# A change to a kernel

A Trainium2 kernel in raw Bass. Each change is traced through the code before it is run; then its result is given, and at the end why.

## The inputs

From the reference program:

~~~python
kernel_name = 'mk_adj_resnorm_d2_adj_r2_55b89d'
~~~

The reference program's inputs, by name, type and shape:

~~~text
x: float32 [8, 1024, 384]
adj: float32 [8, 1024, 1024]
L0_gnn_wq: float32 [384, 384]
L0_gnn_bq: float32 [384]
L0_gnn_wk: float32 [384, 384]
L0_gnn_bk: float32 [384]
L0_gnn_wv: float32 [384, 384]
L0_gnn_bv: float32 [384]
L0_gnn_wo: float32 [384, 384]
L0_gnn_bo: float32 [384]
L0_gnn_w1: float32 [384, 1536]
L0_gnn_b1: float32 [1536]
L0_gnn_w2: float32 [1536, 384]
L0_gnn_b2: float32 [384]
L0_gnn_alpha1: float32 [384]
L0_gnn_gamma1: float32 [384]
L0_gnn_alpha2: float32 [384]
L0_gnn_gamma2: float32 [384]
L1_gnn_Wq: float32 [384, 384]
L1_gnn_bq: float32 [384]
L1_gnn_Wk: float32 [384, 384]
L1_gnn_bk: float32 [384]
L1_gnn_Wv: float32 [384, 384]
L1_gnn_bv: float32 [384]
L1_gnn_beta: float32 []
~~~

## The kernel

This version passes the check below. Parts that the changes do not touch are left out, as marked.

~~~python
from contextlib import ExitStack
import concourse.bass as bass
from concourse import mybir
F32 = mybir.dt.float32
F32R = mybir.dt.float32r
ALU = mybir.AluOpType
ACT = mybir.ActivationFunctionType
P = 128
B, N, D = 8, 1024, 384
FF = 1536
QT = N // P
KT = D // P
CH = 512
NC = N // CH
TPC = CH // P
FT = FF // P
HEADS = (8, 12)
HD = (D // HEADS[0], D // HEADS[1])
GROUP = (2, 4)
VCOL = (64, 32)
RMS_EPS, LN_EPS = 1e-6, 1e-5
MASKED = -9e15
BIG = 3.0e38
STEPS = [QT * h for h in HEADS]
STEP0 = [0, STEPS[0]]
NSTEP = sum(STEPS)
GROUPS = [STEPS[l] // GROUP[l] for l in (0, 1)]
GROUP0 = [0, GROUPS[0]]
NGROUP = sum(GROUPS)
XT_UNITS, QK_UNITS, V_UNITS = KT * NC, KT * 2 * NC, QT
PROJ = XT_UNITS + QK_UNITS + V_UNITS
SPLIT = XT_UNITS + QK_UNITS
TR = 2 * NC * KT
HU = NC * FT
ROOTS = 4 * QT
LN_LAG = 6
def head_pieces(layer, m):
    hd, out, d = HD[layer], [], m * P
    while d < (m + 1) * P:
        n = min(hd - d % hd, (m + 1) * P - d)
        out.append((d - m * P, d // hd, d % hd, n))
        d += n
    return out
def stack_copies(layer, is_k):
    if layer == 0:
        return [(0, 1, 0), (0, 1, 48), (1, 2, 0), (1, 2, 48)] if is_k else [(0, 0, 0), (1, 0, 48)]
    return [(0, 1, 0), (0, 1, 32), (1, 1, 64)] if is_k else [(0, 0, 0), (1, 0, 32), (0, 0, 64)]
def stack_dmas(layer, m, is_k):
    return len(head_pieces(layer, m)) * len(stack_copies(layer, is_k))
def staged(layer, m, is_k):
    n = sum(stack_dmas(0, i, is_k) for i in range(KT)) if layer else 0
    return n + sum(stack_dmas(layer, i, is_k) for i in range(m + 1))
def gnn_kernel(nc, x, adj, wq0, bq0, wk0, bk0, wv0, bv0, wo, bo, w1, b1, w2, b2, al1, ga1, al2, ga2,
               wq1, bq1, wk1, bk1, wv1, bv1, beta, out):
    with ExitStack() as ctx:
        def sb(name, shape, dt=F32, at=ctx):
            return at.enter_context(nc.sbuf_tensor(name, shape, dt))
        def sem(name):
            return ctx.enter_context(nc.semaphore(name))
        def dram(name, shape):
            return nc.dram_tensor(name, shape, F32, kind="Internal").ap()
# ... lines 62 to 65 left out
        X = sb("X", [P, QT, D])
        O = sb("O", [P, QT, D])
        V = sb("V", [P, QT, D])
# ... lines 69 to 74 left out
        betac, powc, epsr, epsl = (small[:, 4 * KT + FT + i:4 * KT + FT + i + 1] for i in range(4))
        ident = sb("ident", [P, P])
        nmax = sb("nmax", [P, QT, HEADS[1]])
        rsum = sb("rsum", [P, QT, HEADS[1]])
        OT = sb("OT", [P, 2, P])
# ... lines 80 to 85 left out
        stg = sb("stg", [P, 2, 2, N], F32R, proj)
        xT = sb("xT", [P, 2, KT, N], F32R, proj)
        wqk = sb("wqk", [P, 4, 2 * KT * P], F32R, proj)
        wv = sb("wv", [P, 2, KT, D], F32R, proj)
        proj.close()
        attn = ExitStack()
        A = sb("A", [P, 3, N], at=attn)
        maskt = sb("maskt", [P, N], at=attn)
        PT = sb("PT", [P, 8, QT, P], at=attn)
        T = sb("T", [P, 3, N], at=attn)
        attn.close()
        ffn = ExitStack()
        hT = sb("hT", [P, 2, 2, CH], F32R, ffn)
        hs = sb("hs", [P, 2, CH], at=ffn)
        sq = sb("sq", [P, D], at=ffn)
        x1T = sb("x1T", [P, NC, 2, KT, CH], F32R, ffn)
# ... lines 102 to 104 left out
        ps = ctx.enter_context(nc.psum_tensor("ps", [P, 8, CH], F32))
        def f32(ap):
            return ap.bitcast(F32)
# ... lines 108 to 118 left out
        wqk_in = [sem(f"wqk_in{i}") for i in range(4)]
        wv_in = sem("wv_in")
        proj_ready = sem("proj_ready")
        proj_hi = sem("proj_hi")
        proj_done = sem("proj_done")
        stg_out = [sem("stg_out_q"), sem("stg_out_k")]
        adj_in = [sem(f"adj_in{i}") for i in range(3)]
        mask_step = sem("mask_step")
        mask_ready = sem("mask_ready")
        scores_ready = sem("scores_ready")
        sum_ready = sem("sum_ready")
        exp_ready = sem("exp_ready")
        pt_ready = sem("pt_ready")
        pt_evacA = sem("pt_evacA")
        pt_evacB = sem("pt_evacB")
        pv_ready = sem("pv_ready")
        ot_evac = sem("ot_evac")
        ob_ready = sem("ob_ready")
        recip_ready = sem("recip_ready")
        norm_done = sem("norm_done")
# ... lines 139 to 168 left out
        def rows(w):
            return w.rearrange("(k p) n -> p k n", p=P)
        PIECES = []
# ... lines 172 to 181 left out
        NP_ = len(PIECES)
        PW = 2 * KT * D
        def split_view(i, part):
            s = arena[:, (i % 3) * PW:(i % 3 + 1) * PW]
            kind = PIECES[i][3]
            if kind == "cols":
                return s.rearrange("p (m h k c) -> p h k m c", m=KT, h=2, k=KT)[:, part]
            if kind == "rows":
                return s.rearrange("p (h k n) -> p h k n", h=2, k=KT)[:, part]
            return s.rearrange("p (f h n) -> p h f n", f=KT, h=2)[:, part]
        def raw_view(i):
            v = raw[:, i % 3, :]
            if PIECES[i][3] == "cols":
                return v.rearrange("p (k m c) -> p k m c", k=KT, m=KT)
            return v.rearrange("p (k n) -> p k n", k=KT)
        def piece_outs(i):
            return len(PIECES[i][2])
        def outs_before(i):
            return sum(piece_outs(j) for j in range(i % 3, i + 1, 3))
        def stack(layer, block, h):
            c = (block * HEADS[layer] + h) * N
            return arena[0:96, c:c + N]
        def v_cols(layer, h):
            return slice(h * HD[layer], (h + 1) * HD[layer])
        def last_of_group(layer, s):
            return s < STEPS[layer] and s % GROUP[layer] == GROUP[layer] - 1
        def wait_alone(eng, sem_, value):
            eng.wait_ge(sem_, value)
            eng.sem_inc(waits_passed, 1)
        def first_weights(sp, l):
            for u in range(4):
                sp.dma_start(f32(wqk[:, u, :]), d_qk[l, u // 2, u % 2]).then_inc(wqk_in[u], 16)
            sp.dma_start(f32(wv[:]).rearrange("p h k n -> p (h k n)"), d_v[l]).then_inc(wv_in, 16)
        def store_and_next(sp, b, t):
            sp.wait_ge(out_ready, b * QT + t + 1)
            sp.dma_start(out[b, t * P:(t + 1) * P, :], O[:, t, :]).then_inc(out_done[t], 16)
            sp.wait_ge(x_free, b * QT + t + 1)
            nb = (b + 1) % B
            sp.dma_start(X[:, t, :], x[nb, t * P:(t + 1) * P, :]).then_inc(x_in[t], 16)
        def rms(link, b, idx, t, gain):
            nc.vector.wait_ge(rms_ready, b * 2 * QT + idx + 1)
            link(nc.vector.scalar_tensor_tensor(out=O[:, t, :], in0=O[:, t, :], scalar=stat[:, t, 2:3], in1=gain,
                                                op0=ALU.mult, op1=ALU.mult))
        def layer_stats(b, src, idx, t):
            nc.vector.bn_stats(stat[:, t, 4:10], src).then_inc(stats_step, 1)
            wait_alone(nc.vector, stats_step, b * 2 * QT + idx + 1)
            nc.vector.bn_aggr(stat[:, t, 10:12], stat[:, t, 4:10]).then_inc(var_ready, 1)
        def layer_norm(b, src, dst, idx, t):
            nc.vector.wait_ge(ln_ready, b * 2 * QT + idx + 1)
            return nc.vector.tensor_scalar(dst, src, stat[:, t, 10:11], stat[:, t, 12:13], ALU.subtract, ALU.mult)
        def inverse_root(pool, b, n, src, eps, dst):
            nc.gpsimd.tensor_tensor(src, src, eps, ALU.add).then_inc(root_step, 1)
            pool.wait_ge(root_step, b * ROOTS + n)
            return nc.gpsimd.tensor_tensor(dst, src, powc, ALU.pow)
        def feed_forward(b, link):
            dve = nc.vector
            def lo_tr(k, hi, lo):
                dve.wait_ge(tr_hi, b * TR + k + 1)
                dve.tensor_tensor(lo, ps[:, 4 + k % 2, :], f32(hi), ALU.subtract).then_inc(tr_lo, 1)
            for c in range(NC):
                for k in range(KT):
                    lo_tr(c * KT + k, oT[:, 0, k, :], oT[:, 1, k, :])
                for j in range(TPC):
                    t = c * TPC + j
                    dve.wait_ge(ao_ready, b * QT + t + 1)
                    dve.tensor_tensor(O[:, t, :], ps[:, 6 + t % 2, 0:D], X[:, t, :], ALU.add).then_inc(ao_read, 1)
                    dve.wait_ge(ao_read, b * QT + t + 1)
                    dve.tensor_tensor(O[:, t, :], O[:, t, :], bo_b, ALU.add).then_inc(res_ready, 1)
                for j in range(TPC):
                    t = c * TPC + j
                    rms(link, b, t, t, al1_b)
                    dve.tensor_tensor(O[:, t, :], O[:, t, :], ga1_b, ALU.add).then_inc(x1_ready, 1)
            for c in range(NC):
                for k in range(KT):
                    lo_tr(NC * KT + c * KT + k, x1T[:, c, 0, k, :], x1T[:, c, 1, k, :])
            def tail_sum(t):
                dve.wait_ge(pre2_ready, b * QT + t + 1)
                dve.wait_ge(y_step, b * HU + (t // TPC + 1) * FT)
                dve.tensor_tensor(O[:, t, :], ps[:, t % TPC, 0:D], O[:, t, :], ALU.add).then_inc(res_ready, 1)
            def tail_norms(t):
                rms(link, b, QT + t, t, al2_b)
                dve.wait_ge(pool_step, b * QT + t + 1)
                link(dve.tensor_tensor(O[:, t, :], O[:, t, :], X[:, t, :], ALU.add))
                layer_stats(b, O[:, t, :], t, t)
            def tail_end(t):
                layer_norm(b, O[:, t, :], X[:, t, :], t, t).then_inc(x_ready, 1)
            for k in range(HU):
                dve.wait_ge(silu_ready, b * HU + k + 1)
                dve.wait_ge(h_hi, b * HU + k + 1)
                dve.tensor_tensor(hT[:, k % 2, 1, :], hs[:, k % 2, :], f32(hT[:, k % 2, 0, :]), ALU.subtract
                                  ).then_inc(h_lo, 1)
                if k == FT:
                    for t in range(TPC):
                        tail_sum(t)
                if k >= FT + 3 and k - FT - 3 < TPC:
                    tail_norms(k - FT - 3)
                if k >= FT + 7 and k - FT - 7 < TPC:
                    tail_end(k - FT - 7)
            for t in range(TPC, QT):
                tail_sum(t)
            for t in range(TPC, QT):
                tail_norms(t)
            for t in range(TPC, QT):
                tail_end(t)
        def out_stats(b, link, t):
            dve = nc.vector
            dve.wait_ge(norm_done, b * NGROUP + GROUP0[1] + (t + 1) * (HEADS[1] // GROUP[1]))
            dve.tensor_tensor(O[:, t, :], O[:, t, :], X[:, t, :], ALU.add).then_inc(x_free, 1)
            dve.wait_ge(x_free, b * QT + t + 1)
            layer_stats(b, O[:, t, :], QT + t, t)
        def transposed_unit(pe, b, k, c, kt):
            if k >= 2:
                pe.wait_ge(tr_lo, b * TR + k - 1)
            for j in range(TPC):
                mm = pe.transpose(ps[:, 4 + k % 2, j * P:(j + 1) * P], O[:, c * TPC + j, kt * P:(kt + 1) * P], ident[:])
            mm.then_inc(tr_ready, 1)
        block = ctx.enter_context(nc.Block())
        @block.sync
        def _(sp):
# ... lines 301 to 316 left out
            with sp.Fori(0, B) as b:
                for l in (0, 1):
                    def load_qk(u):
                        m, is_k = u // 2, u % 2
                        sp.wait_ge(proj_ready, b * 2 * PROJ + l * PROJ + XT_UNITS + NC * (u - 3))
                        sp.dma_start(f32(wqk[:, u % 4, :]), d_qk[l, m, is_k]).then_inc(wqk_in[u % 4], 16)
                    def copy_stacks(u):
                        m, is_k = u // 2, u % 2
                        sp.wait_ge(proj_done, b * 2 * PROJ + l * PROJ + XT_UNITS + NC * (u + 1))
                        for row, h, off, n in head_pieces(l, m):
                            for part, blk, at in stack_copies(l, is_k):
                                dst = arena[at + off:at + off + n, (blk * HEADS[l] + h) * N:(blk * HEADS[l] + h + 1) * N]
                                sp.dma_start(f32(dst), f32(stg[row:row + n, is_k, part, :])).then_inc(stg_out[is_k], 16)
                    if l == 1:
                        sp.wait_ge(ao_ready, b * QT + QT)
                        first_weights(sp, l)
                    for u in range(6):
                        copy_stacks(u)
                        if u + 4 < 6:
                            load_qk(u + 4)
                    for q in range(2):
                        wait_alone(sp, stg_out[q], b * 16 * staged(1, KT - 1, q) + 16 * staged(l, KT - 1, q))
                    for t in range(QT):
                        if t >= 3:
                            sp.wait_ge(sum_ready, b * NSTEP + STEP0[l] + (t - 2) * HEADS[l])
                        sp.dma_start(A[:, t % 3, :], adj[b, t * P:(t + 1) * P, :]).then_inc(adj_in[t % 3], 16)
                        if l == 1 and t >= 3:
                            store_and_next(sp, b, t - 3)
                    if l == 0:
                        sp.wait_ge(scores_ready, b * NSTEP + STEPS[0])
                        for f in range(FT):
                            if f == 1:
                                wait_alone(sp, pt_ready, b * 2 * NSTEP + 2 * STEPS[0])
                                sp.wait_ge(pv_ready, b * NGROUP + GROUPS[0])
                                sp.dma_start(f32(wos[:]).rearrange("p h k n -> p (h k n)"), d_o).then_inc(wo_in, 16)
                            w = 2 * half
                            sp.dma_start(f32(arena[:, f * w:(f + 1) * w]), d_ff[f]).then_inc(ff_in[f], 16)
                    else:
                        wait_alone(sp, pt_ready, b * 2 * NSTEP + 2 * NSTEP)
                        sp.wait_ge(pv_ready, b * NGROUP + NGROUP)
                        first_weights(sp, 0)
                        for t in range(QT - 3, QT):
# ... lines 359 to 367 left out
        def _(pool):
            nc.gpsimd.memset(ident[:], 0.0).then_inc(ident_zero, 1)
            pool.wait_ge(ident_zero, 1)
            nc.gpsimd.affine_select(out=ident[:], in_=ident[:], compare_op=ALU.not_equal, fill=1.0, base=0,
                                    pattern=[[-1, P]], channel_multiplier=1).then_inc(consts_ready, 1)
            nc.gpsimd.memset(powc, -0.5).then_inc(pconst_ready, 1)
            nc.gpsimd.memset(epsr, RMS_EPS).then_inc(pconst_ready, 1)
            nc.gpsimd.memset(epsl, LN_EPS).then_inc(pconst_ready, 1)
            for i, r in enumerate((bo, b2, al1, ga1, al2, ga2)):
                pool.dma_start(rowsc[:, i, :], r.partition_broadcast(P)).then_inc(consts_in, 16)
            for i, r in enumerate((bv0, bv1)):
                pool.dma_start(bvb[:, i, :], r.partition_broadcast(P)).then_inc(consts_in, 16)
            for i, r in enumerate((bq0, bk0, bq1, bk1)):
                pool.dma_start(bqk[:, i // 2, i % 2, :], r.rearrange("(m p) -> p m", p=P),
                               allow_slow_non_contiguous=True).then_inc(bias_in, 16)
            pool.dma_start(b1c, b1.rearrange("(m p) -> p m", p=P), allow_slow_non_contiguous=True).then_inc(bias_in, 16)
            pool.dma_start(betac, beta.partition_broadcast(P)).then_inc(bias_in, 16)
            pool.wait_ge(consts_in, 16 * 8)
            pool.wait_ge(bias_in, 16 * 6)
            pool.wait_ge(pconst_ready, 3)
            with pool.Fori(0, B) as b:
                for t in range(QT):
                    pool.wait_ge(sq_ready, b * 2 * QT + t + 1)
                    inverse_root(pool, b, t + 1, stat[:, t, 0:1], epsr, stat[:, t, 2:3]).then_inc(rms_ready, 1)
                for t in range(QT):
                    pool.wait_ge(x1_ready, b * QT + t + 1)
                    nc.gpsimd.tensor_tensor(X[:, t, :], X[:, t, :], ga2_b, ALU.add).then_inc(pool_step, 1)
                for t in range(QT):
                    pool.wait_ge(tr_ready, b * TR + NC * KT + (t // TPC + 1) * KT)
                    nc.gpsimd.tensor_tensor(O[:, t, :], O[:, t, :], b2_b, ALU.add).then_inc(pre2_ready, 1)
                n = QT
                for c in range(NC):
                    for t in range(c * TPC, (c + 1) * TPC):
                        n += 1
                        pool.wait_ge(sq_ready, b * 2 * QT + QT + t + 1)
                        inverse_root(pool, b, n, stat[:, t, 0:1], epsr, stat[:, t, 2:3]).then_inc(rms_ready, 1)
                    for t in range(c * TPC, (c + 1) * TPC):
                        n += 1
                        pool.wait_ge(var_ready, b * 2 * QT + t + 1)
                        inverse_root(pool, b, n, stat[:, t, 11:12], epsl, stat[:, t, 12:13]).then_inc(ln_ready, 1)
                for t in range(QT + 3):
                    if t >= 3:
                        pool.wait_ge(var_ready, b * 2 * QT + QT + t - 2)
                        inverse_root(pool, b, 3 * QT + t - 2, stat[:, t - 3, 11:12], epsl,
                                     stat[:, t - 3, 12:13]).then_inc(ln_ready, 1)
                    if t >= QT:
                        continue
                    n = t // 3
                    per = [(QT + 2 - i) // 3 for i in range(3)]
                    if t == 0:
                        pool.wait_ge(stg_out[1], b * 16 * staged(1, KT - 1, 1) + 16 * staged(1, KT - 1, 1))
                    else:
                        pool.wait_ge(mask_ready, b * QT + t)
                    wait_alone(pool, adj_in[t % 3], b * 32 * per[t % 3] + 16 * (per[t % 3] + n + 1))
                    nc.gpsimd.tensor_scalar(maskt[:], A[:, t % 3, :], 0.0, MASKED, ALU.is_le, ALU.mult).then_inc(mask_step, 1)
                    wait_alone(pool, mask_step, b * 2 * QT + 2 * t + 1)
                    nc.gpsimd.tensor_scalar(A[:, t % 3, :], A[:, t % 3, :], betac[:, 0:1], None, ALU.mult).then_inc(mask_step, 1)
                    pool.wait_ge(mask_step, b * 2 * QT + 2 * t + 2)
                    nc.gpsimd.tensor_tensor(A[:, t % 3, :], A[:, t % 3, :], maskt[:], ALU.add).then_inc(mask_ready, 1)
        @block.scalar
        def _(act):
            act.wait_ge(bias_in, 16 * 6)
            for l in (0, 1):
                nc.scalar.mul(bqk[:, l, 0, :], bqk[:, l, 0, :], float(HD[l]) ** -0.5).then_inc(w_scaled, 1)
            scaled = 2
            for i in range(NP_):
                act.wait_ge(raw_in[i % 3], 16 * (i // 3 + 1))
                if PIECES[i][1] is not None:
                    nc.scalar.mul(raw[:, i % 3, :], raw[:, i % 3, :], PIECES[i][1]).then_inc(w_scaled, 1)
                    scaled += 1
                    act.wait_ge(w_scaled, scaled)
                if i >= 3:
                    act.wait_ge(split_out[i % 3], 16 * outs_before(i - 3))
                nc.scalar.copy(split_view(i, 0), raw_view(i)).then_inc(w_hi, 1)
            with act.Fori(0, B) as b:
                for l in (0, 1):
                    for u in range(SPLIT):
                        g = l * PROJ + u
                        act.wait_ge(proj_ready, b * 2 * PROJ + g + 1)
                        src = ps[:, g % 8, :]
                        if u < XT_UNITS:
                            k, c = u // NC, u % NC
                            nc.scalar.copy(xT[:, 0, k, c * CH:(c + 1) * CH], src).then_inc(proj_hi, 1)
                        else:
                            v = u - XT_UNITS
                            m, is_k, c = v // (2 * NC), v // NC % 2, v % NC
                            if c == 0 and m > 0:
                                act.wait_ge(stg_out[is_k], b * 16 * staged(1, KT - 1, is_k) + 16 * staged(l, m - 1, is_k))
                            nc.scalar.activation(stg[:, is_k, 0, c * CH:(c + 1) * CH], src, ACT.Identity,
                                                 bias=bqk[:, l, is_k, m:m + 1]).then_inc(proj_hi, 1)
                    n = STEPS[l]
                    for i in range(-2, n + 3):
                        if i >= 2 and last_of_group(l, i - 2):
                            g = (i - 2) // GROUP[l]
                            act.wait_ge(pv_ready, b * NGROUP + GROUP0[l] + g + 1)
                            if g >= 2:
                                act.wait_ge(ob_ready, b * NGROUP + GROUP0[l] + g - 1)
                            nc.scalar.copy(OT[:, g % 2, :], ps[:, 6, 0:P]).then_inc(ot_evac, 1)
                        if 0 <= i < n:
                            act.wait_ge(pt_ready, b * 2 * NSTEP + 2 * (STEP0[l] + i) + 1)
                            if i >= 8:
                                act.wait_ge(pv_ready, b * NGROUP + GROUP0[l] + (i - 8) // GROUP[l] + 1)
                            nc.scalar.copy(PT[:, i % 8, 0:4, :], ps[:, 4, :].rearrange("p (k q) -> p k q", k=4)
                                           ).then_inc(pt_evacA, 1)
                        s = i + 2
                        if s < n:
                            t, h = s // HEADS[l], s % HEADS[l]
                            act.wait_ge(sum_ready, b * NSTEP + STEP0[l] + s + 1)
                            nc.scalar.activation(T[:, s % 3, :], T[:, s % 3, :], ACT.Exp, bias=nmax[:, t, h:h + 1],
                                                 scale=-1.0, accum_out=rsum[:, t, h:h + 1]).then_inc(exp_ready, 1)
                    if l == 0:
                        def hi_tr(k, dst):
                            act.wait_ge(tr_ready, b * TR + k + 1)
                            nc.scalar.copy(dst, ps[:, 4 + k % 2, :]).then_inc(tr_hi, 1)
                        def square(idx, t):
                            act.wait_ge(res_ready, b * 2 * QT + idx + 1)
                            if idx >= 1:
                                act.wait_ge(sq_ready, b * 2 * QT + idx)
                            nc.scalar.activation(sq[:], O[:, t, :], ACT.Square, scale=float(D) ** -0.5,
                                                 accum_out=stat[:, t, 0:1]).then_inc(sq_ready, 1)
                        for c in range(NC):
                            for k in range(KT):
                                if c > 0 and k == 0:
                                    act.wait_ge(ao_ready, b * QT + c * TPC)
                                hi_tr(c * KT + k, oT[:, 0, k, :])
                            for j in range(TPC):
# ... lines 494 to 497 left out
                        for k in range(HU):
                            f = k % FT
                            act.wait_ge(h_ready, b * HU + k + 1)
                            if k >= 2:
                                act.wait_ge(h_lo, b * HU + k - 1)
                            nc.scalar.activation(hs[:, k % 2, :], ps[:, 4 + k % 4, :], ACT.Silu,
                                                 bias=b1c[:, f:f + 1]).then_inc(silu_ready, 1)
                            if k >= 2:
                                act.wait_ge(y_step, b * HU + k - 1)
                            nc.scalar.activation(hT[:, k % 2, 0, :], ps[:, 4 + k % 4, :], ACT.Silu,
                                                 bias=b1c[:, f:f + 1]).then_inc(h_hi, 1)
                            if k >= FT + 2 and k - FT - 2 < TPC:
                                square(QT + k - FT - 2, k - FT - 2)
# ... lines 511 to 513 left out
        def _(dve):
# ... lines 515 to 519 left out
            LINKS = QT * 3
            with dve.Fori(0, B) as b:
                chain = [0]
                def link(ins):
                    chain[0] += 1
                    ins.then_inc(dve_step, 1)
                    dve.wait_ge(dve_step, b * LINKS + chain[0])
                for l in (0, 1):
                    for u in range(PROJ):
# ... lines 529 to 539 left out
                        elif u < SPLIT:
# ... lines 541 to 543 left out
                            nc.vector.scalar_tensor_tensor(
                                out=stg[:, is_k, 1, sl], in0=src, scalar=bqk[:, l, is_k, m:m + 1],
                                in1=f32(stg[:, is_k, 0, sl]), op0=ALU.add, op1=ALU.subtract).then_inc(proj_done, 1)
                        else:
                            t = u - SPLIT
                            nc.vector.tensor_tensor(V[:, t, :], src[:, 0:D], bvb[:, l, :], ALU.add).then_inc(proj_done, 1)
                    n = STEPS[l]
                    G, hd, vc = GROUP[l], HD[l], VCOL[l]
                    for i in range(-2, n + 3 + LN_LAG + 1):
                        e = i - 3 - LN_LAG
                        if l == 1 and e >= 0 and e % HEADS[1] == HEADS[1] - 1 and e < n:
                            t = e // HEADS[1]
                            layer_norm(b, O[:, t, :], O[:, t, :], QT + t, t).then_inc(out_ready, 1)
                        if i >= 3 and last_of_group(l, i - 3):
                            g = (i - 3) // G
                            t, h0 = g * G // HEADS[l], g * G % HEADS[l]
                            dve.wait_ge(recip_ready, b * NGROUP + GROUP0[l] + g + 1)
                            dve.wait_ge(ob_ready, b * NGROUP + GROUP0[l] + g + 1)
                            nc.vector.tensor_tensor(
                                O[:, t, h0 * hd:(h0 + G) * hd].rearrange("p (h d) -> p h d", h=G),
                                ps[:, 7, 0:P].rearrange("p (h d) -> p h d", h=G)[:, :, 0:hd],
                                rsum[:, t, h0:h0 + G].unsqueeze(2).to_broadcast([P, G, hd]),
                                ALU.mult).then_inc(norm_done, 1)
                            if l == 1 and (g + 1) % (HEADS[1] // G) == 0:
                                out_stats(b, link, t)
                        if i >= 2 and last_of_group(l, i - 2):
                            g = (i - 2) // G
                            t, h0 = g * G // HEADS[l], g * G % HEADS[l]
                            dve.wait_ge(exp_ready, b * NSTEP + STEP0[l] + i - 1)
                            nc.vector.reciprocal(rsum[:, t, h0:h0 + G], rsum[:, t, h0:h0 + G]).then_inc(recip_ready, 1)
                        s = i + 2
                        if s < n:
                            t, h = s // HEADS[l], s % HEADS[l]
                            if h == 0:
                                if l == 1:
                                    dve.wait_ge(mask_ready, b * QT + t + 1)
                                else:
                                    per = (QT + 2 - t % 3) // 3
                                    dve.wait_ge(adj_in[t % 3], b * 32 * per + 16 * (t // 3 + 1))
                            if s >= 3:
                                dve.wait_ge(pt_ready, b * 2 * NSTEP + 2 * (STEP0[l] + s - 3) + 2)
                            wait_alone(dve, scores_ready, b * NSTEP + STEP0[l] + s + 1)
                            nc.vector.tensor_tensor_reduce(
                                T[:, s % 3, :].rearrange("p (a n) -> p a n", a=2), ps[:, 2 * (s % 2):2 * (s % 2) + 2, :],
                                A[:, t % 3, :].rearrange("p (a n) -> p a n", a=2), -1.0, BIG, ALU.add, ALU.min,
                                nmax[:, t, h:h + 1]).then_inc(sum_ready, 1)
                        if 0 <= i < n:
                            dve.wait_ge(pt_ready, b * 2 * NSTEP + 2 * (STEP0[l] + i) + 2)
                            if i >= 8:
                                dve.wait_ge(pv_ready, b * NGROUP + GROUP0[l] + (i - 8) // G + 1)
                            nc.vector.tensor_copy(PT[:, i % 8, 4:8, :], ps[:, 5, :].rearrange("p (k q) -> p k q", k=4)
                                                  ).then_inc(pt_evacB, 1)
                    if l == 0:
                        feed_forward(b, link)
                assert chain[0] == LINKS, chain[0]
        @block.tensor
        def _(pe):
            pe.wait_ge(consts_ready, 1)
            def split_product(dst, a_hi, a_lo, b_hi, b_lo, first, last):
                pe.matmul(dst, a_hi, b_hi, start=first, stop=False)
                pe.matmul(dst, a_hi, b_lo, start=False, stop=False)
                return pe.matmul(dst, a_lo, b_hi, start=False, stop=last)
            with pe.Fori(0, B) as b:
                for l in (0, 1):
                    for u in range(PROJ):
# ... lines 609 to 627 left out
                        elif u < SPLIT:
# ... lines 629 to 631 left out
                            if c == 0:
                                per = (2 if i % 4 < 2 else 1)
                                pe.wait_ge(wqk_in[i % 4], b * 32 * per + l * 16 * per + 16 * (i // 4 + 1))
                            if v == 0:
                                pe.wait_ge(proj_done, b * 2 * PROJ + l * PROJ + XT_UNITS)
# ... lines 637 to 641 left out
                        else:
# ... lines 643 to 646 left out
                            for k in range(KT):
                                mm = split_product(bank[:, 0:D], xT[:, 0, k, sl], xT[:, 1, k, sl], wv[:, 0, k, :], wv[:, 1, k, :],
                                                   k == 0, k == KT - 1)
                        mm.then_inc(proj_ready, 1)
                    n, G, vc = STEPS[l], GROUP[l], VCOL[l]
                    for q in range(2):
                        pe.wait_ge(stg_out[q], b * 16 * staged(1, KT - 1, q) + 16 * staged(l, KT - 1, q))
                    pe.wait_ge(proj_done, b * 2 * PROJ + (l + 1) * PROJ)
                    for i in range(-2, n + 3):
                        s = i + 2
                        if s < n:
                            t, h = s // HEADS[l], s % HEADS[l]
                            if s >= 2:
                                pe.wait_ge(sum_ready, b * NSTEP + STEP0[l] + s - 1)
                            q_s = stack(l, 0, h)[:, t * P:(t + 1) * P]
                            for c in range(NC):
                                dst, sl = ps[:, 2 * (s % 2) + c, :], slice(c * CH, (c + 1) * CH)
                                mm = pe.matmul(dst, q_s, stack(l, 1, h)[:, sl], start=True, stop=(l == 1))
                                if l == 0:
                                    mm = pe.matmul(dst, q_s, stack(l, 2, h)[:, sl], start=False, stop=True)
                            mm.then_inc(scores_ready, 1)
                        if 0 <= i < n:
                            pe.wait_ge(exp_ready, b * NSTEP + STEP0[l] + i + 1)
                            for part, evac in ((0, pt_evacA), (1, pt_evacB)):
                                if i >= 1:
                                    pe.wait_ge(evac, b * NSTEP + STEP0[l] + i)
                                for k in range(4):
                                    kk = part * 4 + k
                                    mm = pe.transpose(ps[:, 4 + part, k * P:(k + 1) * P],
                                                      T[:, i % 3, kk * P:(kk + 1) * P], ident[:])
                                mm.then_inc(pt_ready, 1)
                        if i >= 2 and last_of_group(l, i - 2):
                            g = (i - 2) // G
                            pe.wait_ge(ot_evac, b * NGROUP + GROUP0[l] + g + 1)
                            if g >= 1:
                                pe.wait_ge(norm_done, b * NGROUP + GROUP0[l] + g)
                            pe.transpose(ps[:, 7, 0:P], OT[:, g % 2, :], ident[:]).then_inc(ob_ready, 1)
                        if i >= 1 and last_of_group(l, i - 1):
                            g = (i - 1) // G
                            pe.wait_ge(pt_evacA, b * NSTEP + STEP0[l] + i)
                            pe.wait_ge(pt_evacB, b * NSTEP + STEP0[l] + i)
                            if g >= 1:
                                pe.wait_ge(ot_evac, b * NGROUP + GROUP0[l] + g)
                            for k in range(QT):
                                for j in range(G):
                                    s2 = g * G + j
                                    mm = pe.matmul(ps[j * vc:j * vc + HD[l], 6, 0:P], V[:, k, v_cols(l, s2 % HEADS[l])],
                                                   PT[:, s2 % 8, k, :], start=(k == 0), stop=(k == QT - 1))
                            mm.then_inc(pv_ready, 1)
                    if l == 0:
                        pe.wait_ge(norm_done, b * NGROUP + GROUPS[0])
                        for c in range(NC):
                            for k in range(KT):
                                transposed_unit(pe, b, c * KT + k, c, k)
                            if c == 0:
                                pe.wait_ge(wo_in, b * 16 + 16)
                            pe.wait_ge(tr_lo, b * TR + (c + 1) * KT)
                            for j in range(TPC):
# ... lines 705 to 708 left out
                                for k in range(KT):
                                    mm = split_product(ps[:, 6 + t % 2, 0:D], oT[:, 0, k, sl], oT[:, 1, k, sl],
                                                       wos[:, 0, k, :], wos[:, 1, k, :], k == 0, k == KT - 1)
                                mm.then_inc(ao_ready, 1)
                        for c in range(NC):
                            pe.wait_ge(x1_ready, b * QT + (c + 1) * TPC)
                            for k in range(KT):
                                transposed_unit(pe, b, NC * KT + c * KT + k, c, k)
                        def hidden(k):
# ... lines 718 to 728 left out
                            for kk in range(KT):
                                mm = split_product(ps[:, 4 + k % 4, :], w[:, 0, kk, :], w[:, 1, kk, :],
                                                   x1T[:, c, 0, kk, :], x1T[:, c, 1, kk, :], kk == 0, kk == KT - 1)
                            mm.then_inc(h_ready, 1)
                        def result(k):
                            c, f = k // FT, k % FT
                            pe.wait_ge(h_lo, b * HU + k + 1)
                            w = arena[:, f * 2 * half + half:(f + 1) * 2 * half].rearrange("p (h n) -> p h n", h=2)
                            for j in range(TPC):
                                if c > 0 and f == 0:
                                    pe.wait_ge(res_ready, b * 2 * QT + QT + (c - 1) * TPC + j + 1)
                                sl = slice(j * P, (j + 1) * P)
                                mm = split_product(ps[:, j, 0:D], hT[:, k % 2, 0, sl], hT[:, k % 2, 1, sl],
                                                   w[:, 0, :], w[:, 1, :], f == 0, f == FT - 1)
                            mm.then_inc(y_step, 1)
                        hidden(0)
                        hidden(1)
# ... lines 746 to 751 left out
_INS = ['x', 'adj'] + ['L0_gnn_' + n for n in _L0] + ['L1_gnn_' + n for n in _L1]
def kernel(**inputs):
# ... lines 754 to 759 left out
    for name in _INS:
# ... lines 761 to 764 left out
        args.append(nc.dram_tensor(f"in_{name}", a.shape, _mybir.dt.from_np(a.dtype), kind="ExternalInput").ap())
    o = nc.dram_tensor("out_0", (B, N, D), _mybir.dt.float32, kind="ExternalOutput").ap()
# ... lines 767 to 770 left out
~~~

## The check

Each version is built for the chip and then run in the instruction-level simulator with its race detector on. The run must end, and the outputs must be finite and agree with the reference within bounds. A version can fail by a data race, a semaphore race, a deadlock, NaN or inf, wrong values, a read of memory that it has not written, or a refusal by the build. The simulator fills memory that was never written with NaN and refuses most reads of bytes that still belong to an earlier tile.

## Change 1, to the kernel above

~~~diff
--- before.py
+++ after.py
@@ -33,6 +33,11 @@
 TR = 2 * NC * KT
 HU = NC * FT
 ROOTS = 4 * QT
+AHEAD = 3
+TS = AHEAD + 1
+PTS = 8
+AS = 2
+ADJ_USES = QT // AS
 LN_LAG = 6
 def head_pieces(layer, m):
     hd, out, d = HD[layer], [], m * P
@@ -89,10 +94,10 @@
         wv = sb("wv", [P, 2, KT, D], F32R, proj)
         proj.close()
         attn = ExitStack()
-        A = sb("A", [P, 3, N], at=attn)
+        A = sb("A", [P, AS, N], at=attn)
         maskt = sb("maskt", [P, N], at=attn)
-        PT = sb("PT", [P, 8, QT, P], at=attn)
-        T = sb("T", [P, 3, N], at=attn)
+        PT = sb("PT", [P, PTS, QT, P], at=attn)
+        T = sb("T", [P, TS, N], at=attn)
         attn.close()
         ffn = ExitStack()
         hT = sb("hT", [P, 2, 2, CH], F32R, ffn)
@@ -122,7 +127,7 @@
         proj_hi = sem("proj_hi")
         proj_done = sem("proj_done")
         stg_out = [sem("stg_out_q"), sem("stg_out_k")]
-        adj_in = [sem(f"adj_in{i}") for i in range(3)]
+        adj_in = [sem(f"adj_in{i}") for i in range(AS)]
         mask_step = sem("mask_step")
         mask_ready = sem("mask_ready")
         scores_ready = sem("scores_ready")
@@ -337,9 +342,9 @@
                     for q in range(2):
                         wait_alone(sp, stg_out[q], b * 16 * staged(1, KT - 1, q) + 16 * staged(l, KT - 1, q))
                     for t in range(QT):
-                        if t >= 3:
-                            sp.wait_ge(sum_ready, b * NSTEP + STEP0[l] + (t - 2) * HEADS[l])
-                        sp.dma_start(A[:, t % 3, :], adj[b, t * P:(t + 1) * P, :]).then_inc(adj_in[t % 3], 16)
+                        if t >= AS:
+                            sp.wait_ge(sum_ready, b * NSTEP + STEP0[l] + (t - AS + 1) * HEADS[l])
+                        sp.dma_start(A[:, t % AS, :], adj[b, t * P:(t + 1) * P, :]).then_inc(adj_in[t % AS], 16)
                         if l == 1 and t >= 3:
                             store_and_next(sp, b, t - 3)
                     if l == 0:
@@ -412,18 +417,16 @@
                                      stat[:, t - 3, 12:13]).then_inc(ln_ready, 1)
                     if t >= QT:
                         continue
-                    n = t // 3
-                    per = [(QT + 2 - i) // 3 for i in range(3)]
                     if t == 0:
                         pool.wait_ge(stg_out[1], b * 16 * staged(1, KT - 1, 1) + 16 * staged(1, KT - 1, 1))
                     else:
                         pool.wait_ge(mask_ready, b * QT + t)
-                    wait_alone(pool, adj_in[t % 3], b * 32 * per[t % 3] + 16 * (per[t % 3] + n + 1))
-                    nc.gpsimd.tensor_scalar(maskt[:], A[:, t % 3, :], 0.0, MASKED, ALU.is_le, ALU.mult).then_inc(mask_step, 1)
+                    wait_alone(pool, adj_in[t % AS], b * 32 * ADJ_USES + 16 * (ADJ_USES + t // AS + 1))
+                    nc.gpsimd.tensor_scalar(maskt[:], A[:, t % AS, :], 0.0, MASKED, ALU.is_le, ALU.mult).then_inc(mask_step, 1)
                     wait_alone(pool, mask_step, b * 2 * QT + 2 * t + 1)
-                    nc.gpsimd.tensor_scalar(A[:, t % 3, :], A[:, t % 3, :], betac[:, 0:1], None, ALU.mult).then_inc(mask_step, 1)
+                    nc.gpsimd.tensor_scalar(A[:, t % AS, :], A[:, t % AS, :], betac[:, 0:1], None, ALU.mult).then_inc(mask_step, 1)
                     pool.wait_ge(mask_step, b * 2 * QT + 2 * t + 2)
-                    nc.gpsimd.tensor_tensor(A[:, t % 3, :], A[:, t % 3, :], maskt[:], ALU.add).then_inc(mask_ready, 1)
+                    nc.gpsimd.tensor_tensor(A[:, t % AS, :], A[:, t % AS, :], maskt[:], ALU.add).then_inc(mask_ready, 1)
         @block.scalar
         def _(act):
             act.wait_ge(bias_in, 16 * 6)
@@ -456,24 +459,24 @@
                             nc.scalar.activation(stg[:, is_k, 0, c * CH:(c + 1) * CH], src, ACT.Identity,
                                                  bias=bqk[:, l, is_k, m:m + 1]).then_inc(proj_hi, 1)
                     n = STEPS[l]
-                    for i in range(-2, n + 3):
-                        if i >= 2 and last_of_group(l, i - 2):
-                            g = (i - 2) // GROUP[l]
+                    for i in range(-2, n + GROUP[l] + 2):
+                        if i > GROUP[l] and last_of_group(l, i - GROUP[l] - 1):
+                            g = (i - GROUP[l] - 1) // GROUP[l]
                             act.wait_ge(pv_ready, b * NGROUP + GROUP0[l] + g + 1)
                             if g >= 2:
                                 act.wait_ge(ob_ready, b * NGROUP + GROUP0[l] + g - 1)
-                            nc.scalar.copy(OT[:, g % 2, :], ps[:, 6, 0:P]).then_inc(ot_evac, 1)
+                            nc.scalar.copy(OT[:, g % 2, :], ps[:, 6 + g % 2, 0:P]).then_inc(ot_evac, 1)
                         if 0 <= i < n:
                             act.wait_ge(pt_ready, b * 2 * NSTEP + 2 * (STEP0[l] + i) + 1)
-                            if i >= 8:
-                                act.wait_ge(pv_ready, b * NGROUP + GROUP0[l] + (i - 8) // GROUP[l] + 1)
-                            nc.scalar.copy(PT[:, i % 8, 0:4, :], ps[:, 4, :].rearrange("p (k q) -> p k q", k=4)
+                            if i >= PTS:
+                                act.wait_ge(pv_ready, b * NGROUP + GROUP0[l] + (i - PTS) // GROUP[l] + 1)
+                            nc.scalar.copy(PT[:, i % PTS, 0:4, :], ps[:, 4, :].rearrange("p (k q) -> p k q", k=4)
                                            ).then_inc(pt_evacA, 1)
                         s = i + 2
                         if s < n:
                             t, h = s // HEADS[l], s % HEADS[l]
                             act.wait_ge(sum_ready, b * NSTEP + STEP0[l] + s + 1)
-                            nc.scalar.activation(T[:, s % 3, :], T[:, s % 3, :], ACT.Exp, bias=nmax[:, t, h:h + 1],
+                            nc.scalar.activation(T[:, s % TS, :], T[:, s % TS, :], ACT.Exp, bias=nmax[:, t, h:h + 1],
                                                  scale=-1.0, accum_out=rsum[:, t, h:h + 1]).then_inc(exp_ready, 1)
                     if l == 0:
                         def hi_tr(k, dst):
@@ -549,19 +552,19 @@
                             nc.vector.tensor_tensor(V[:, t, :], src[:, 0:D], bvb[:, l, :], ALU.add).then_inc(proj_done, 1)
                     n = STEPS[l]
                     G, hd, vc = GROUP[l], HD[l], VCOL[l]
-                    for i in range(-2, n + 3 + LN_LAG + 1):
-                        e = i - 3 - LN_LAG
+                    for i in range(-AHEAD, n + G + 2 + LN_LAG + 1):
+                        e = i - G - 2 - LN_LAG
                         if l == 1 and e >= 0 and e % HEADS[1] == HEADS[1] - 1 and e < n:
                             t = e // HEADS[1]
                             layer_norm(b, O[:, t, :], O[:, t, :], QT + t, t).then_inc(out_ready, 1)
-                        if i >= 3 and last_of_group(l, i - 3):
-                            g = (i - 3) // G
+                        if i >= G + 2 and last_of_group(l, i - G - 2):
+                            g = (i - G - 2) // G
                             t, h0 = g * G // HEADS[l], g * G % HEADS[l]
                             dve.wait_ge(recip_ready, b * NGROUP + GROUP0[l] + g + 1)
                             dve.wait_ge(ob_ready, b * NGROUP + GROUP0[l] + g + 1)
                             nc.vector.tensor_tensor(
                                 O[:, t, h0 * hd:(h0 + G) * hd].rearrange("p (h d) -> p h d", h=G),
-                                ps[:, 7, 0:P].rearrange("p (h d) -> p h d", h=G)[:, :, 0:hd],
+                                ps[:, 6 + g % 2, 0:P].rearrange("p (h d) -> p h d", h=G)[:, :, 0:hd],
                                 rsum[:, t, h0:h0 + G].unsqueeze(2).to_broadcast([P, G, hd]),
                                 ALU.mult).then_inc(norm_done, 1)
                             if l == 1 and (g + 1) % (HEADS[1] // G) == 0:
@@ -571,27 +574,26 @@
                             t, h0 = g * G // HEADS[l], g * G % HEADS[l]
                             dve.wait_ge(exp_ready, b * NSTEP + STEP0[l] + i - 1)
                             nc.vector.reciprocal(rsum[:, t, h0:h0 + G], rsum[:, t, h0:h0 + G]).then_inc(recip_ready, 1)
-                        s = i + 2
+                        s = i + AHEAD
                         if s < n:
                             t, h = s // HEADS[l], s % HEADS[l]
                             if h == 0:
                                 if l == 1:
                                     dve.wait_ge(mask_ready, b * QT + t + 1)
                                 else:
-                                    per = (QT + 2 - t % 3) // 3
-                                    dve.wait_ge(adj_in[t % 3], b * 32 * per + 16 * (t // 3 + 1))
-                            if s >= 3:
-                                dve.wait_ge(pt_ready, b * 2 * NSTEP + 2 * (STEP0[l] + s - 3) + 2)
+                                    dve.wait_ge(adj_in[t % AS], b * 32 * ADJ_USES + 16 * (t // AS + 1))
+                            if s >= TS:
+                                dve.wait_ge(pt_ready, b * 2 * NSTEP + 2 * (STEP0[l] + s - TS) + 2)
                             wait_alone(dve, scores_ready, b * NSTEP + STEP0[l] + s + 1)
                             nc.vector.tensor_tensor_reduce(
-                                T[:, s % 3, :].rearrange("p (a n) -> p a n", a=2), ps[:, 2 * (s % 2):2 * (s % 2) + 2, :],
-                                A[:, t % 3, :].rearrange("p (a n) -> p a n", a=2), -1.0, BIG, ALU.add, ALU.min,
+                                T[:, s % TS, :].rearrange("p (a n) -> p a n", a=2), ps[:, 2 * (s % 2):2 * (s % 2) + 2, :],
+                                A[:, t % AS, :].rearrange("p (a n) -> p a n", a=2), -1.0, BIG, ALU.add, ALU.min,
                                 nmax[:, t, h:h + 1]).then_inc(sum_ready, 1)
                         if 0 <= i < n:
                             dve.wait_ge(pt_ready, b * 2 * NSTEP + 2 * (STEP0[l] + i) + 2)
-                            if i >= 8:
-                                dve.wait_ge(pv_ready, b * NGROUP + GROUP0[l] + (i - 8) // G + 1)
-                            nc.vector.tensor_copy(PT[:, i % 8, 4:8, :], ps[:, 5, :].rearrange("p (k q) -> p k q", k=4)
+                            if i >= PTS:
+                                dve.wait_ge(pv_ready, b * NGROUP + GROUP0[l] + (i - PTS) // G + 1)
+                            nc.vector.tensor_copy(PT[:, i % PTS, 4:8, :], ps[:, 5, :].rearrange("p (k q) -> p k q", k=4)
                                                   ).then_inc(pt_evacB, 1)
                     if l == 0:
                         feed_forward(b, link)
@@ -652,8 +654,8 @@
                     for q in range(2):
                         pe.wait_ge(stg_out[q], b * 16 * staged(1, KT - 1, q) + 16 * staged(l, KT - 1, q))
                     pe.wait_ge(proj_done, b * 2 * PROJ + (l + 1) * PROJ)
-                    for i in range(-2, n + 3):
-                        s = i + 2
+                    for i in range(-AHEAD, n + G + 2):
+                        s = i + AHEAD
                         if s < n:
                             t, h = s // HEADS[l], s % HEADS[l]
                             if s >= 2:
@@ -673,26 +675,27 @@
                                 for k in range(4):
                                     kk = part * 4 + k
                                     mm = pe.transpose(ps[:, 4 + part, k * P:(k + 1) * P],
-                                                      T[:, i % 3, kk * P:(kk + 1) * P], ident[:])
+                                                      T[:, i % TS, kk * P:(kk + 1) * P], ident[:])
                                 mm.then_inc(pt_ready, 1)
-                        if i >= 2 and last_of_group(l, i - 2):
-                            g = (i - 2) // G
+                        if i > G and last_of_group(l, i - G - 1):
+                            g = (i - G - 1) // G
                             pe.wait_ge(ot_evac, b * NGROUP + GROUP0[l] + g + 1)
-                            if g >= 1:
-                                pe.wait_ge(norm_done, b * NGROUP + GROUP0[l] + g)
-                            pe.transpose(ps[:, 7, 0:P], OT[:, g % 2, :], ident[:]).then_inc(ob_ready, 1)
-                        if i >= 1 and last_of_group(l, i - 1):
-                            g = (i - 1) // G
-                            pe.wait_ge(pt_evacA, b * NSTEP + STEP0[l] + i)
-                            pe.wait_ge(pt_evacB, b * NSTEP + STEP0[l] + i)
-                            if g >= 1:
-                                pe.wait_ge(ot_evac, b * NGROUP + GROUP0[l] + g)
-                            for k in range(QT):
+                            pe.transpose(ps[:, 6 + g % 2, 0:P], OT[:, g % 2, :], ident[:]).then_inc(ob_ready, 1)
+                        if G <= i < n + G:
+                            g, part = i // G - 1, i % G
+                            if part == 0:
+                                pe.wait_ge(pt_evacA, b * NSTEP + STEP0[l] + i)
+                                pe.wait_ge(pt_evacB, b * NSTEP + STEP0[l] + i)
+                                if g >= 2:
+                                    pe.wait_ge(norm_done, b * NGROUP + GROUP0[l] + g - 1)
+                            for k in range(part * QT // G, (part + 1) * QT // G):
                                 for j in range(G):
                                     s2 = g * G + j
-                                    mm = pe.matmul(ps[j * vc:j * vc + HD[l], 6, 0:P], V[:, k, v_cols(l, s2 % HEADS[l])],
-                                                   PT[:, s2 % 8, k, :], start=(k == 0), stop=(k == QT - 1))
-                            mm.then_inc(pv_ready, 1)
+                                    mm = pe.matmul(ps[j * vc:j * vc + HD[l], 6 + g % 2, 0:P],
+                                                   V[:, k, v_cols(l, s2 % HEADS[l])],
+                                                   PT[:, s2 % PTS, k, :], start=(k == 0), stop=(k == QT - 1))
+                            if part == G - 1:
+                                mm.then_inc(pv_ready, 1)
                     if l == 0:
                         pe.wait_ge(norm_done, b * NGROUP + GROUPS[0])
                         for c in range(NC):
~~~

### Trace

1. Hunks in order.
- Constants: AHEAD=3, TS=4, PTS=8, AS=2, ADJ_USES=4.
- `A` goes from 3 slots to 2, `T` from 3 to 4, `PT` stays at 8. Net SBUF size is unchanged.
- `adj_in` goes from 3 semaphores to 2.
- SP: the adj load waits on `sum_ready` at (t-1)·HEADS for t≥2 and fills slot t%2.
- Pool: `adj_in` counts and `A` slot.
- ACT: OT evacuation moves to i = last step + G+1 and reads bank 6+g%2; exp uses `T` slot s%4.
- DVE: the reduce runs 3 ahead; normalisation at last step + G+2 from bank 6+g%2; `layer_norm` lag e = i-G-2-LN_LAG.
- PE: scores run 3 ahead; the back-transpose goes into bank 6+g%2 and loses its `norm_done` wait; PV is spread over G iterations, bank 6+g%2, with a `norm_done` wait for g≥2 replacing the `ot_evac` wait.

2. `adj_in` counts. Each slot takes 4 loads a layer, 8 a batch: 128 = 32·ADJ_USES. Layer 0, t=7: DVE waits 16·4=64. Layer 1, t=0: Pool waits 16·5=80; t=7: 128. Each slot has its own semaphore, and the next load on it waits for `sum_ready` covering all heads of tile t-2, so only one DMA is in flight per semaphore. Counts agree.

3. Banks 6/7. For group g: PE accumulates at i=(g+1)G..(g+2)G-1 and increments `pv_ready` on the last part. Last step of g is (g+1)G-1, so ACT copies at i=(g+2)G, PE transposes at i=(g+2)G after `ot_evac` g+1, and DVE normalises at i=(g+2)G+1. Can PV of g+2, starting at i=(g+3)G in the same bank, overwrite early? `pe.wait_ge(norm_done, ... + g - 1)` for group g+2 asks for g+1 normalisations, which includes group g. That closes it. PV of g+1 is open in the other bank while g is transposed. Scores use banks 0-3 and P transposes 4-5, so no `start=True` clears an open group. Heads sit at partitions j·vc: separate quadrants. Last group of layer 1: g=23, transpose at i=100, inside range(…, 96+4+2); normalisation at i=101, inside DVE's range.

4. `PT` ring. Layer 1, i=8: ACT and DVE wait `pv_ready` ≥ 1 (group 0). PE runs PV of group 0 at i=4..7, needing evacuations up to count 4. Satisfied before i=8. PE at i=8 waits evac count 8 (step 7), which needs no `pv_ready`. No cycle. For i=12: `pv_ready` 2, PV at i=8..11, with no `norm_done` wait for g=1. Group 2 at i=12 waits `norm_done` 1, made by DVE at i=9 after `ob_ready` from PE i=8. It proceeds.

5. `T` ring. Reduce of s waits `pt_ready` for step s-4 (both parts) before writing slot s%4. DVE iteration i needs step i-1 transposed; PE iteration i-1 needs scores s=i+2 first (`sum_ready` ≥ s-1, DVE iteration i-3) and `exp_ready` i. ACT does exp of s at iteration s-2. DVE iteration i also needs scores i+3, from PE iteration i, whose first wait is `sum_ready` i+2 (step i+1, DVE iteration i-2). All point backwards.

6. Layer 0 adj ring. Load t=2 waits `sum_ready` 8 (steps 0-7); DVE needs it at s=16. Free in time.

7. Layer 1: SP order. The program is load t, then `store_and_next(sp, b, t - 3)` for t≥3, which begins `sp.wait_ge(out_ready, b * QT + t + 1)`. The store lag of 3 is unchanged. Sequence: load 0, 1, 2, 3, store 0, load 4, store 1, load 5, …
Load 4 is issued only after `out_ready` for tile 0 and `x_free` 1. `layer_norm` of tile 0: e=11, i = 11+4+2+6 = 23. At DVE iteration 23 the reduces issued so far run to s=25 (iteration 22), tile 2. That needs `mask_ready` 3 at s=24 (i=21). Load 2 waits `sum_ready` 12, long met. So the SP side needs load t≤2 only, and in general `layer_norm` of tile t at i=12t+23 needs tile t+2 masked; store t follows load t+3. The SP ordering alone gives no cycle.

8. Layer 1: Pool order. Pool iteration p first does, for p≥3, `pool.wait_ge(var_ready, b * 2 * QT + QT + t - 2)` and the inverse root for tile p-3, incrementing `ln_ready`; then it masks tile p after `adj_in`. So the root of tile 0 comes at p=3, after mask 2 and before mask 3. `layer_norm` of tile 0 at i=23 waits `ln_ready` QT+1: needs mask 2 finished (load 2, met) and `var_ready` from `out_stats` of tile 0. Tile 0's last group is g=2, last step 11, normalised at i=17, followed by `out_stats`. Met before 23.
Tile t generally: root at p=t+3 follows mask of tile t+2. Mask t+2 needs load t+2, which waits `sum_ready` (t+1)·12, i.e. step 12t+11, DVE iteration 12t+8, and follows store t-2 (issued after load t+1), needing `layer_norm` t-2 at i=12t-1. Both precede i=12t+23.

9. Does DVE block earlier on a mask? Tile u's first step s=12u is at i=12u-3 and waits `mask_ready` u+1. Pool p=u first needs `var_ready` of tile u-3 (i=12(u-3)+17=12u-19, earlier). Load u needs `sum_ready` (u-1)·12, step 12u-13 at i=12u-16, earlier; and store u-4, needing `layer_norm` u-4 at i=12u-25, earlier. For u=4: i=45 against 29, 32, 23. For u=7: i=81 against 65, 68, 59. No deadlock. Last `layer_norm`: e=95, i=107, range ends at 96+4+2+6+1=109. Tail stores lie partly in left-out lines.

10. `A` slot in layer 1. Load t overwrites the slot of t-2 after its twelve reduces; those waited on `mask_ready`, which Pool's last write incremented. `maskt` reuse keeps its `mask_ready` wait.

11. `OT` reuse: ACT waits `ob_ready` g-1 (transpose of g-2). Reciprocal stays at last step + 2, before normalisation at + G+2, with `recip_ready` waited.

12. Unwritten PSUM in bank 7. ACT now copies `ps[:, 7, 0:P]` across 128 partitions. In layer 0 PV writes partitions 0-47 and 64-111 only; 48-63 and 112-127 hold older data. The projection writes bank g%8 (`src = ps[:, g % 8, :]` on ACT), 26 units, so bank 7 is fully written by units 7 and 15 with finite values. A transpose through the identity moves those rows into columns 48-63 and 112-127, which `[:, :, 0:hd]` skips. After g=0 the leftover is the earlier transposed output, finite.

13. Layer entry and exit. Groups 0 and 1 have no `norm_done` wait; PE has waited `proj_done` for all 26 units before the loop, covering projection reads of banks 6/7. After layer 0, `pe.wait_ge(norm_done, b * NGROUP + GROUPS[0])` precedes reuse. After layer 1 the next projection's waits are left out; bank 7 was read by the last normalisation before the change as well (g=23 gives bank 7), while bank 6 is now read by DVE for g=22, earlier in DVE's queue. The swap of 4 KiB between `A` and `T` shifts `maskt` and `PT` inside the same aliased range, and the total is equal. The `stg_out` waits of SP, Pool and PE and the `pt_ready`/`pv_ready` waits before `wos` and `first_weights` still cover entry and exit.

14. Weighing. Every printed wait was found satisfiable and ordered. The riskiest new access is PV of g+2 writing bank 6+g%2 while DVE reads the transposed group g there; the `norm_done` wait at part 0 closes it. The remaining risk lies in aliasing after the layout shift and in left-out lines. The forecast is a pass.

Verdict before the run: it passes the check (chance of passing: 77 in 100).

### Result

The version passed the check.

## Why change 1 passed

A near version failed with a data race:

~~~text
PsumBankConflict: PSUM bank conflict (core 0): PE WRITE(ps) and the earlier DVE READ(ps) both use PSUM bank 7, partitions 0-31, and nothing orders them: the earlier instruction is DVE instruction #292 and engine PE is only synchronized with DVE instructions through #291.
Prior Instruction I-4360 : DVE TensorTensor wait:S[ob_ready]>=R[DVE_tmp_4356] out=[dt.float32@O_set+2784:[[3072, 128], [1, 96]]] in=[dt.float32@ps_set+3712:[[4096, 128], [64, 2], [1, 48]], dt.float32@rsum_set+86:[[96, 128], [1, 2], [0, 48]]] op=AluOpType.mult  update:S[norm_done]++1
[cut]
~~~

From that version to this one (the hunks that bear on the fault; one other is left out):

~~~diff
--- before.py
+++ after.py
@@ -565,5 +565,5 @@
                             nc.vector.tensor_tensor(
                                 O[:, t, h0 * hd:(h0 + G) * hd].rearrange("p (h d) -> p h d", h=G),
-                                ps[:, 7, g % 2 * P:(g % 2 + 1) * P].rearrange("p (h d) -> p h d", h=G)[:, :, 0:hd],
+                                ps[:, 6 + g % 2, 0:P].rearrange("p (h d) -> p h d", h=G)[:, :, 0:hd],
                                 rsum[:, t, h0:h0 + G].unsqueeze(2).to_broadcast([P, G, hd]),
                                 ALU.mult).then_inc(norm_done, 1)
@@ -681,7 +681,5 @@
                             g = (i - G - 1) // G
                             pe.wait_ge(ot_evac, b * NGROUP + GROUP0[l] + g + 1)
-                            if g >= 2:
-                                pe.wait_ge(norm_done, b * NGROUP + GROUP0[l] + g - 1)
-                            pe.transpose(ps[:, 7, g % 2 * P:(g % 2 + 1) * P], OT[:, g % 2, :], ident[:]).then_inc(ob_ready, 1)
+                            pe.transpose(ps[:, 6 + g % 2, 0:P], OT[:, g % 2, :], ident[:]).then_inc(ob_ready, 1)
                         if G <= i < n + G:
                             g, part = i // G - 1, i % G
@@ -690,9 +688,9 @@
                                 pe.wait_ge(pt_evacB, b * NSTEP + STEP0[l] + i)
                                 if g >= 2:
-                                    pe.wait_ge(ot_evac, b * NGROUP + GROUP0[l] + g - 1)
+                                    pe.wait_ge(norm_done, b * NGROUP + GROUP0[l] + g - 1)
                             for k in range(part * QT // G, (part + 1) * QT // G):
                                 for j in range(G):
                                     s2 = g * G + j
-                                    mm = pe.matmul(ps[j * vc:j * vc + HD[l], 6, g % 2 * P:(g % 2 + 1) * P],
+                                    mm = pe.matmul(ps[j * vc:j * vc + HD[l], 6 + g % 2, 0:P],
                                                    V[:, k, v_cols(l, s2 % HEADS[l])],
                                                    PT[:, s2 % PTS, k, :], start=(k == 0), stop=(k == QT - 1))
~~~

The exposed place is PSUM banks 6 and 7. The Trainium skill page "PSUM — Partial Sum Buffer" states the rule: two engines on one bank × quadrant collide even at different addresses.

The near version alternated two 128-column slices of bank 7, `ps[:, 7, g % 2 * P:(g % 2 + 1) * P]`. Its transpose of group g waited on `norm_done` for group g-2 only, while DVE could still be reading group g-1 there. In I-4360, `ps_set+3712` is 7·512+128, `O_set+2784` is 7·384+96 and `rsum_set+86` is 7·12+2. That is layer 0, group 29, normalised at DVE i=63.

The PE side is cut. It is likely the transpose of group 30 at i=64. Before that, the `pe.wait_ge(evac, ...)` under `0 <= i < n` ordered each such pair; at i=64=n it is skipped.

This version gives each parity a bank, `6 + g % 2`, so group 30 goes to bank 6. Bank 7 is next written by the PV of group 31, behind `pe.wait_ge(norm_done, b * NGROUP + GROUP0[l] + g - 1)`, count 30, which includes group 29. Before the change, a `norm_done` wait at `+ g` guarded the single bank 7. The chip is not run.

The trace in hindsight. Step 3 decided it: one bank per parity, and the `norm_done` wait before the PV of g+2. One clause of step 3 is false: "PV of g+1 is open in the other bank while g is transposed". At i=(g+2)G PE issues the transpose of g before the first matmul of the PV of g+1, so no PV group is open then, and the finding stands.

Step 12 is false in one clause: "After g=0 the leftover is the earlier transposed output". Group 1 is the first group in bank 7 and finds projection data there; the claim holds from g=2. Both kinds of leftover are finite, so the finding stands.

Step 12 inferred PE's projection bank from ACT's `src`. Steps 9 and 13 rested on left-out lines (tail stores, the next projection's waits). The pass settles those and the aliasing doubt of step 14 for the simulator run.

To carry over. When a PSUM result is double-buffered, check that the two slots share no bank × quadrant, or else that a wait orders each PE write against the other slot's reader. Run the tail iterations by hand, where waits under `i < n` drop out.
